# A change to a kernel

A Trainium2 kernel in Tile for eight cores. Each change is traced through the code before it is run; then its result is given, and at the end why.

## The inputs

From the reference program:

~~~python
kernel_name = 'mk_decoder_postln_d1_seqx_r4_3d5645'
~~~

The reference program's inputs, by name, type and shape, before any split over the cores:

~~~text
x: bfloat16 [8, 512, 256]
ctx_768: bfloat16 [8, 512, 192]
L0_attn_Wq: bfloat16 [256, 512]
L0_attn_Wk: bfloat16 [256, 512]
L0_attn_Wv: bfloat16 [256, 512]
L0_attn_Wo: bfloat16 [512, 256]
L0_attn_bo: bfloat16 [256]
L0_xattn_Wq: bfloat16 [256, 256]
L0_xattn_Wk: bfloat16 [192, 256]
L0_xattn_Wv: bfloat16 [192, 256]
L0_xattn_Wo: bfloat16 [256, 256]
L0_xattn_bo: bfloat16 [256]
L0_ffn_U1: bfloat16 [256, 64]
L0_ffn_V1: bfloat16 [64, 1024]
L0_ffn_b1: bfloat16 [1024]
L0_ffn_U2: bfloat16 [1024, 64]
L0_ffn_V2: bfloat16 [64, 256]
L0_ffn_b2: bfloat16 [256]
~~~

## The kernel

This version passes the check below.

~~~python
import concourse.bass as bass
import concourse.tile as tile
from concourse import mybir
from concourse.libnrt import PhysicalAddress, get_dma_mask_from_physical, logical_to_physical_core_id
from concourse.masks import make_identity
BF = mybir.dt.bfloat16
F32 = mybir.dt.float32
ACT = mybir.ActivationFunctionType
ALU = mybir.AluOpType
AX = mybir.AxisListType
ENG = mybir.EngineType
SYNC = mybir.DependencyInfo(mybir.DependencyClass.Sync, mybir.DependencyReason.DATA)
BODY = (ENG.PE, ENG.Activation, ENG.DVE, ENG.Pool, ENG.SP)
def input_shard_spec():
    b = ("core_a", "core_b", "hbm")
    return {"x": (b, None, None), "ctx_768": (b, None, None)}
def kernel(tc, ins, outs):
    nc = tc.nc
    out = outs[0]
    mm = nc.tensor.matmul
    with (
        tc.tile_pool(name="w", bufs=1) as wp,
        tc.tile_pool(name="s", bufs=2) as sp,
        tc.tile_pool(name="ps", bufs=1, space=bass.MemoryType.PSUM) as ps,
    ):
        def W(shape, name, dt=BF):
            return wp.tile(shape, dt, name=name)
        def S(shape, name, dt=BF, bufs=2):
            return sp.tile(shape, dt, name=name, bufs=bufs)
        five = ps.tile([128, 5, 512], F32, name="five")
        turn = [0]
        past, writer, reader = [], {}, {}
        tracked = [True]
        def touch(op, banks, write, also=()):
            if not tracked[0]:
                return
            ins = op.ins
            keep = [o for o, bs, w in past if (w or write) and not bs.isdisjoint(banks)] + [o.ins for o in also]
            for e in (ENG.PE, ENG.Activation, ENG.DVE):
                if e != ins.engine:
                    tc.declare_no_dep(ins, group=f"five {e}", keep=[o for o in keep if o.engine == e], reason="other bank")
            need = {}
            for b in banks:
                for o in (reader.get(b), None if write else writer.get(b)):
                    if o is not None:
                        need[o.name] = o
                if write:
                    writer[b] = ins
                    reader.pop(b, None)
                else:
                    reader[b] = ins
            for name in (n for n, o in need.items() if o.engine != ins.engine):
                tc.add_manual_dep(ins, name, SYNC, reason="same bank")
            tc.add_to_no_dep_group(f"five {ins.engine}", ins)
            past.append((ins, frozenset(banks), write))
        def big():
            turn[0] ^= 2
            return five[:, turn[0]:turn[0] + 2, :]
        def mid(shape, name, dt=F32):
            return ps.tile(shape, dt, name=name, tag="mid", bufs=3)
        ones = W([128, 128], "ones")
        nc.vector.memset(ones[:], 1.0)
        wide = ones[:].unsqueeze(1).to_broadcast([128, 4, 128])
        sel = W([128, 2], "sel")
        nc.vector.memset(sel[:], 0.0)
        nc.vector.memset(sel[0:64, 0:1], 1.0)
        nc.vector.memset(sel[64:128, 1:2], 1.0)
        zrow = W([1, 128], "zrow")
        nc.vector.memset(zrow[:], 0.0)
        ct = W([128, 4, 128], "ct")
        nc.vector.memset(ct[:], 0.0)
        pTs = [W([65, 128], f"pT{i}") for i in range(2)]
        qss = [W([65, 128], f"qs{i}") for i in range(4)]
        for b in pTs + qss:
            nc.vector.memset(b[64:65, :], 1.0)
        every = [W([128, 8, 256], f"every{t}") for t in range(4)]
        y3 = [W([128, 256], f"y3_{t}") for t in range(4)]
        xn = W([128, 4, 256], "xn")
        nc.sync.dma_start(out=xn[:], in_=ins["x"][0].rearrange("(t p) d -> p t d", p=128))
        def load(name, shape, rearr, eng, **kw):
            t = W(shape, name)
            eng.dma_start(out=t[:], in_=ins[name].rearrange(rearr, **kw))
            return t
        wk = load("L0_attn_Wk", [128, 2, 512], "(c p) h -> p c h", nc.sync, p=128)
        wv = load("L0_attn_Wv", [128, 2, 512], "(c p) h -> p c h", nc.sync, p=128)
        wq = load("L0_attn_Wq", [128, 2, 512], "(c p) h -> p c h", nc.sync, p=128)
        cn = W([128, 4, 192], "cn")
        nc.sync.dma_start(out=cn[:], in_=ins["ctx_768"][0].rearrange("(p t) d -> p t d", p=128))
        xwk = load("L0_xattn_Wk", [96, 2, 256], "(c p) h -> p c h", nc.sync, p=96)
        wo = load("L0_attn_Wo", [128, 4, 256], "(c p) h -> p c h", nc.sync, p=128)
        xwv = load("L0_xattn_Wv", [96, 2, 256], "(c p) h -> p c h", nc.sync, p=96)
        xwq = load("L0_xattn_Wq", [128, 2, 256], "(c p) h -> p c h", nc.sync, p=128)
        bo = W([128, 2, 256], "bo")
        nc.sync.dma_start(out=bo[:, 0, :], in_=ins["L0_attn_bo"][None, :].to_broadcast([128, 256]))
        nc.sync.dma_start(out=bo[:, 1, :], in_=ins["L0_xattn_bo"][None, :].to_broadcast([128, 256]))
        ident = W([128, 128], "ident")
        make_identity(nc, ident[:])
        ident = ident[:]
        mhalf = W([128, 1], "mhalf", F32)
        scr = W([128, 1], "scr", F32)
        nc.gpsimd.memset(mhalf[:], -0.5)
        nc.gpsimd.memset(scr[:], 1.0)
        nc.gpsimd.tensor_tensor(scr[:], scr[:], mhalf[:], ALU.pow)
        va = W([128, 4, 16, 17], "va")
        nc.gpsimd.memset(va[:], 1.0)
        u1 = W([128, 2, 128], "u1")
        nc.gpsimd.memset(u1[:], 0.0)
        u2 = W([128, 8, 128], "u2")
        nc.gpsimd.memset(u2[:], 0.0)
        xb = W([128, 4, 256], "xb", F32)
        nc.gpsimd.tensor_tensor(xb[:], xn[:], bo[:, 0:1, :].to_broadcast([128, 4, 256]), ALU.add)
        xwo = load("L0_xattn_Wo", [128, 2, 256], "(c p) h -> p c h", nc.gpsimd, p=128)
        nc.gpsimd.dma_start(out=u1[:, :, 0:64], in_=ins["L0_ffn_U1"].rearrange("(c p) h -> p c h", p=128))
        nc.gpsimd.dma_start(out=u2[:, :, 0:64], in_=ins["L0_ffn_U2"].rearrange("(c p) h -> p c h", p=128))
        v1 = W([65, 1024], "v1")
        nc.gpsimd.dma_start(out=v1[0:64, :], in_=ins["L0_ffn_V1"][:, :])
        nc.gpsimd.dma_start(out=v1[64:65, :], in_=ins["L0_ffn_b1"][None, :])
        v2 = W([65, 256], "v2")
        nc.gpsimd.dma_start(out=v2[0:64, :], in_=ins["L0_ffn_V2"][:, :])
        nc.gpsimd.dma_start(out=v2[64:65, :], in_=ins["L0_ffn_b2"][None, :])
        with tc.collective(replica_groups=[list(range(8))], shared_outs=[e[:] for e in every], sems=4) as cc:
            def send(t):
                for arm in tc.SwitchCoreId([ENG.Pool, ENG.SP], n=128):
                    rank = arm.logical % 8
                    root = logical_to_physical_core_id(arm.logical - rank)
                    pa = PhysicalAddress.from_phys(root)
                    mask = get_dma_mask_from_physical(arm.pa.phys, root)
                    cc.remote_dma(
                        every[t][:, rank, :], y3[t][:], remote_sem=cc.sems[t],
                        pid=pa.pnc, routing_id=pa.rid, dma_engine_mask=mask,
                    )
                    if rank == 0:
                        senders = [logical_to_physical_core_id(arm.logical + r) for r in range(8)]
                        total = sum(get_dma_mask_from_physical(p, root).bit_count() for p in senders)
                        cc.wait_inc(cc.sems[t], total, acquire=[every[t][:]])
                        nc.sync.dma_start(
                            out=out[:, t * 128:(t + 1) * 128, :].rearrange("r p d -> p r d"), in_=every[t][:]
                        )
            with tc.manual_schedule(engines={ENG.PE, ENG.Activation, ENG.DVE, ENG.Pool}):
                def idle(n):
                    for _ in range(n):
                        p = mid([128, 4, 128], "warm")
                        mm(p[:], ones[:], wide, start=True, stop=True)
                idle(6)
                masks = W([128, 8], "masks", F32)
                nc.vector.tensor_reduce(masks[:], ident.rearrange("p (h d) -> p h d", h=8), AX.X, ALU.add)
                maskb = W([128, 8], "maskb")
                nc.vector.tensor_copy(maskb[:], masks[:])
                xT = W([128, 2, 512], "xT")
                expk = W([128, 4, 512], "expk")
                eq = W([128, 4, 512], "eq")
                v = W([128, 4, 512], "v")
                for t in range(4):
                    p = mid([128, 2, 128], "xTp", BF)
                    for c in range(2):
                        nc.tensor.transpose(p[:, c, :], xn[:, t, c * 128:(c + 1) * 128], ident)
                    dst = xT[:, :, t * 128:(t + 1) * 128]
                    if t % 2:
                        nc.scalar.copy(dst, p[:])
                    else:
                        nc.vector.tensor_copy(dst, p[:])
                for t in range(4):
                    p = mid([128, 512], "kp")
                    for c in range(2):
                        mm(p[:], xT[:, c, t * 128:(t + 1) * 128], wk[:, c, :], start=c == 0, stop=c == 1)
                    nc.scalar.activation(expk[:, t, :], p[:], ACT.Exp)
                for tt in range(2):
                    p = big()
                    b0 = turn[0]
                    for i in range(2):
                        t = 2 * tt + i
                        for c in range(2):
                            touch(mm(p[:, i, :], xT[:, c, t * 128:(t + 1) * 128], wv[:, c, :], start=c == 0, stop=c == 1), {b0 + i}, True)
                    if tt:
                        touch(nc.vector.tensor_copy(v[:, 2:4, :], p), {b0, b0 + 1}, False)
                    else:
                        touch(nc.scalar.copy(v[:, 0:2, :], p), {b0, b0 + 1}, False)
                rk = W([128, 4], "rk", F32)
                def key_sums():
                    ksp = mid([128, 4], "ksp")
                    for j in range(4):
                        for t in range(4):
                            mm(ksp[:, j:j + 1], expk[:, t, j * 128:(j + 1) * 128], ones[:, 0:1], start=t == 0, stop=t == 3)
                    nc.vector.tensor_scalar(rk[:], ksp[:], 8.0, None, ALU.mult)
                    nc.vector.reciprocal(rk[:], rk[:])
                for j in range(4):
                    p = five[:, 4, :] if j == 3 else mid([128, 512], "qp")[:]
                    for c in range(2):
                        o = mm(p, wq[:, c, j * 128:(j + 1) * 128], xT[:, c, :], start=c == 0, stop=c == 1)
                        if j == 3:
                            touch(o, {4}, True)
                    o = nc.scalar.activation(eq[:, j, :], p, ACT.Exp)
                    if j == 3:
                        touch(o, {4}, False)
                key_sums()
                zr = W([128, 4, 8, 1], "zr")
                def contexts():
                    ctp = mid([128, 4, 128], "ctp")
                    for j in range(4):
                        for t in range(4):
                            sl = expk[:, t, j * 128:(j + 1) * 128]
                            mm(ctp[:, j, :], v[:, t, j * 128:(j + 1) * 128], sl, start=t == 0, stop=t == 3)
                    nc.vector.tensor_copy(ct[0:64, :, 0:64], ctp[0:64, :, 0:64])
                    nc.vector.tensor_copy(ct[64:128, :, 64:128], ctp[64:128, :, 64:128])
                def query_sums():
                    zp = mid([128, 4, 8], "zp")
                    for t in range(4):
                        for j in range(4):
                            mm(zp[:, t, 2 * j:2 * j + 2], eq[:, j, t * 128:(t + 1) * 128], sel[:], start=True, stop=True)
                    with nc.allow_low_precision("bf16 normaliser"):
                        nc.vector.reciprocal(zr[:, 0:2].rearrange("p t h o -> p t (h o)"), zp[:, 0:2])
                        nc.vector.reciprocal(zr[:, 2:4].rearrange("p t h o -> p t (h o)"), zp[:, 2:4])
                contexts()
                query_sums()
                qn = W([128, 4, 4, 128], "qn")
                def queries_mm(t):
                    p = mid([128, 4, 128], "rp")
                    for h in range(8):
                        half = slice(64 * (h % 2), 64 * (h % 2) + 64)
                        mm(p[half, h // 2, :], zr[:, t, h, :].to_broadcast([128, 64]), ident, start=True, stop=True)
                    return p
                def queries(t, p):
                    nc.vector.tensor_tensor(qn[:, t], eq[:, :, t * 128:(t + 1) * 128], p[:], ALU.mult)
                cT = W([96, 2, 512], "cT")
                kT = [W([128, 512], f"kT{c}") for c in range(2)]
                kz = [[W([128, 512], f"kz{g}_{c}") for c in range(2)] for g in range(8)]
                def keys():
                    p = big()
                    for c in range(2):
                        for d in range(2):
                            touch(mm(p[:, c, :], xwk[:, d, c * 128:(c + 1) * 128], cT[:, d, :], start=d == 0, stop=d == 1), {turn[0] + c}, True)
                    for c in range(2):
                        touch(nc.scalar.copy(kT[c][:], p[:, c, :]), {turn[0] + c}, False)
                def spread(pair, c):
                    for g in (2 * pair, 2 * pair + 1):
                        nc.vector.tensor_scalar(kz[g][c][:], kT[c][:], masks[:, g:g + 1], None, ALU.mult)
                def values_mm(t):
                    p = mid([128, 16, 16], "vxp")
                    for d in range(2):
                        mm(p[:].rearrange("p h d -> p (h d)"), cT[:, d, t * 128:(t + 1) * 128], xwv[:, d, :], start=d == 0, stop=d == 1)
                    nc.scalar.copy(va[:, t, :, 0:16], p[:])
                def stats(yp, banks=None):
                    st = S([128, 6], "st", F32, 3)
                    o = nc.vector.bn_stats(st[:], yp)
                    if banks:
                        touch(o, banks, False)
                    mv = S([128, 2], "mv", F32, 3)
                    nc.vector.bn_aggr(mv[:], st[:])
                    rs = S([128, 1], "rs", F32, 3)
                    ve = S([128, 1], "ve", F32, 3)
                    nc.vector.tensor_scalar(ve[:], mv[:, 1:2], 1e-5, None, ALU.add)
                    nc.gpsimd.tensor_tensor(rs[:], ve[:], mhalf[:], ALU.pow)
                    return mv, rs
                def norm(dst, yp, mv, rs, banks=None):
                    o = nc.vector.tensor_scalar(dst, yp, mv[:, 0:1], rs[:], ALU.subtract, ALU.mult)
                    if banks:
                        touch(o, banks, False)
                def transpose256(dst, src):
                    p = mid([128, 2, 128], "tp", BF)
                    for c in range(2):
                        nc.tensor.transpose(p[:, c, :], src[:, c * 128:(c + 1) * 128], ident)
                    nc.vector.tensor_copy(dst, p[:])
                x1T = W([128, 4, 2, 128], "x1T")
                qT = W([128, 2, 512], "qT")
                cws = [W([128, 256], f"cw{j}") for j in range(4)]
                scaled = []
                y1s, mvs, x1s, x1b = {}, {}, {}, {}
                def residual1():
                    yp = five[:, 4, 0:256]
                    touch(mm(yp, ones[0:1, :], bo[0:1, 0, :], start=True, stop=False), {4}, True)
                    for c in range(2):
                        touch(mm(yp[:, c * 128:(c + 1) * 128], xT[:, c, 0:128], ident, start=False, stop=False), {4}, True)
                    y1s[0] = yp
                def attend_mm(t):
                    if t:
                        y1s[t] = mid([128, 256], "yp")[:]
                    for j in range(4):
                        o = mm(y1s[t], qn[:, t, j, :], cws[j][:], start=t > 0 and j == 0, stop=j == 3)
                        if not t:
                            touch(o, {4}, True, scaled)
                def attend_sum(t):
                    if t:
                        yp = y1s[t]
                        y1s[t] = S([128, 256], "y1", F32, 4)[:]
                        nc.vector.tensor_tensor(y1s[t], yp, xb[:, t, :], ALU.add)
                    mvs[t] = stats(y1s[t], None if t else {4})
                def attend(t):
                    attend_mm(t)
                    attend_sum(t)
                def attend_norm(t):
                    x1s[t] = S([128, 256], "x1", BF, 4)
                    norm(x1s[t][:], y1s[t], *mvs[t], None if t else {4})
                    x1b[t] = S([128, 256], "x1b", F32, 4)
                    nc.gpsimd.tensor_tensor(x1b[t][:], x1s[t][:], bo[:, 1, :], ALU.add)
                def prefix(t):
                    transpose256(x1T[:, t], x1s[t][:])
                    yield 2
                    p = mid([128, 2, 128], "qTp")
                    for c in range(2):
                        for d in range(2):
                            mm(p[:, c, :], xwq[:, d, c * 128:(c + 1) * 128], x1T[:, t, d, :], start=d == 0, stop=d == 1)
                    nc.vector.tensor_copy(qT[:, :, t * 128:(t + 1) * 128], p[:])
                    yield 1
                ops = {}
                def score(i, b, shift=None):
                    t, s = divmod(i, 8)
                    c, pair = divmod(s, 4)
                    p = five[:, (2 * i + b) % 5, :]
                    if shift is not None:
                        rows = shift[:].unsqueeze(1).to_broadcast([16, 4, 128])
                        mm(p.rearrange("p (m n) -> p m n", m=4), pick[:, 2 * s + b, :], rows, start=True, stop=False)
                    for mc in range(4):
                        ms = slice(mc * 128, (mc + 1) * 128)
                        o = mm(p[:, ms], kz[2 * pair + b][c][:, ms], qT[:, c, t * 128:(t + 1) * 128], start=shift is None, stop=shift is None or mc == 3)
                        touch(o, {(2 * i + b) % 5}, True)
                def expo(i):
                    P = S([128, 2, 512], "P", BF, 4)
                    lo = min(2 * i % 5, (2 * i + 1) % 5)
                    src = five[:, 0:5:4, :] if 2 * i % 5 == 4 else five[:, lo:lo + 2, :]
                    touch(nc.scalar.activation(P[:], src, ACT.Exp, scale=0.25), {2 * i % 5, (2 * i + 1) % 5}, False)
                    return P
                def weigh(i, P):
                    t, s = divmod(i, 8)
                    if s == 0:
                        ops[t] = mid([128, 16, 17], "op")
                    for b in range(2):
                        h = 2 * s + b
                        k = 1 - b if 2 * i % 5 == 4 else b
                        for mc in range(4):
                            mm(ops[t][:, h, :], P[:, k, mc * 128:(mc + 1) * 128], va[:, mc, h, :], start=mc == 0, stop=mc == 3)
                hs = [W([128, 1024], f"h{t}", F32) for t in range(3)]
                gs = [W([128, 1024], f"g{t}") for t in range(4)]
                x2s = [W([128, 256], f"x2_{t}") for t in range(4)]
                x2Ts = [W([128, 2, 128], f"x2T{t}") for t in range(4)]
                q2s, y3s = {}, {}
                def weighted(t):
                    rec = S([128, 16, 1], "rec", F32)
                    nc.vector.reciprocal(rec[:], ops[t][:, :, 16:17])
                    on = S([128, 256], "on")
                    nc.vector.tensor_tensor(on[:].rearrange("p (h d) -> p h d", h=16), ops[t][:, :, 0:16], rec[:].to_broadcast([128, 16, 16]), ALU.mult)
                    return on
                def suffix(t):
                    on = weighted(t)
                    yield 2
                    oT = S([128, 2, 128], "oT")
                    transpose256(oT[:], on[:])
                    yield 1
                    yp = mid([128, 256], "y2p")
                    for c in range(2):
                        mm(yp[:], oT[:, c, :], xwo[:, c, :], start=c == 0, stop=c == 1)
                    y2 = S([128, 256], "y2", F32)
                    nc.vector.tensor_tensor(y2[:], yp[:], x1b[t][:], ALU.add)
                    st = stats(y2[:])
                    yield 4
                    norm(x2s[t][:], y2[:], *st)
                    yield 2
                    transpose256(x2Ts[t][:], x2s[t][:])
                    yield 2
                    pp = mid([128, 128], "pp")
                    for c in range(2):
                        mm(pp[:], u1[:, c, :], x2Ts[t][:, c, :], start=c == 0, stop=c == 1)
                    pT = pTs[t % 2]
                    nc.vector.tensor_copy(pT[0:64, :], pp[0:64, :])
                    yield 2
                    for half in range(2):
                        hp = mid([128, 512], "hp")
                        for f in range(4):
                            mm(hp[:, f * 128:(f + 1) * 128], v1[:, (4 * half + f) * 128:(4 * half + f + 1) * 128], pT[:], start=True, stop=True)
                        nc.vector.tensor_copy(hs[t][:, half * 512:(half + 1) * 512], hp[:])
                        yield 1
                def gate(t):
                    nc.scalar.activation(gs[t][:], hs[t][:], ACT.Gelu_apprx_tanh)
                def narrow_mm(t, fs):
                    for f in fs:
                        mm(q2s[t][:], u2[:, f, :], gs[t][:, f * 128:(f + 1) * 128], start=f == 0, stop=f == 7)
                def narrow(t):
                    q2s[t] = mid([128, 128], "fq")
                    narrow_mm(t, range(8))
                def residual3(t, yp):
                    o = [mm(yp, zrow[:], bo[0:1, 1, :], start=True, stop=False)]
                    for c in range(2):
                        o.append(mm(yp[:, c * 128:(c + 1) * 128], x2Ts[t][:, c, :], ident, start=False, stop=False))
                    if t < 3:
                        for k in o:
                            touch(k, {t}, True)
                    y3s[t] = yp
                def widen(t):
                    o = mm(y3s[t], qss[t][:], v2[:], start=False, stop=True)
                    if t < 3:
                        touch(o, {t}, True)
                def finish(t):
                    norm(y3[t][:], y3s[t], *mvs[t], {t} if t < 3 else None)
                chk = W([128, 128], "chk", F32)
                ok = W([128, 164], "ok")
                bad = W([1, 1], "bad", mybir.dt.int32)
                top = W([128, 36], "top")
                ksq = [W([128, 512], f"ksq{c}") for c in range(2)]
                def check_keys():
                    p = mid([128, 8, 8], "kk")
                    for c in range(2):
                        for m in range(4):
                            mm(p[:, 4 * c + m, :], ksq[c][:, m * 128:(m + 1) * 128], maskb[:], start=True, stop=True)
                    nc.vector.tensor_copy(chk[:, 0:64], p[:].rearrange("p a b -> p (a b)"))
                qsqs = [W([128, 2, 128], f"qsq{t}") for t in range(4)]
                def squares(src, dst):
                    for a, b in zip(src, dst):
                        nc.gpsimd.tensor_tensor(b[:], a[:], a[:], ALU.mult)
                def square_queries(t):
                    sl = qT[:, :, t * 128:(t + 1) * 128]
                    nc.gpsimd.tensor_tensor(qsqs[t][:], sl, sl, ALU.mult)
                def check_queries(ts):
                    p = mid([128, 3, 2, 8], "qq")
                    for k, t in enumerate(ts):
                        for c in range(2):
                            mm(p[:, k, c, :], qsqs[t][:, c, :], maskb[:], start=True, stop=True)
                    n = len(ts)
                    dst = chk[:, 64 + 16 * ts[0]:64 + 16 * (ts[0] + n)]
                    nc.vector.tensor_copy(dst, p[:, 0:n].rearrange("p k a b -> p (k a b)"))
                def check_sums():
                    for val, a, n in ((rk[:], 0, 4), (zr[:].rearrange("p t h o -> p (t h o)"), 4, 32)):
                        nc.gpsimd.tensor_scalar(top[:, a:a + n], val, 1e25, None, ALU.is_le)
                        nc.gpsimd.tensor_scalar(ok[:, a:a + n], val, 1e-30, None, ALU.is_ge)
                    nc.gpsimd.tensor_tensor(ok[:, 0:36], ok[:, 0:36], top[:], ALU.mult)
                def check_all():
                    nc.gpsimd.tensor_scalar(ok[:, 36:164], chk[:], 289.0, None, ALU.is_le)
                def verdict():
                    p = mid([1, 164], "cnt")
                    mm(p[:], ones[:, 0:1], ok[:], start=True, stop=True)
                    cnt = W([1, 1], "cnt", F32)
                    nc.vector.tensor_reduce(cnt[:], p[:], AX.X, ALU.add)
                    nc.vector.tensor_scalar(bad[:], cnt[:], 128 * 164 - 0.5, None, ALU.is_lt)
                pick = W([16, 16, 128], "pick")
                pick2 = W([8, 8, 64], "pick2")
                nkT = W([4, 128], "nkT")
                nkB = W([4, 4, 128], "nkB")
                nqT = W([8, 512], "nqT")
                def negT(dst, mx, n):
                    neg = S([128, 16], "neg")
                    nc.vector.tensor_scalar(neg[:, 0:n], mx, -1.0, None, ALU.mult)
                    p = mid([16, 128], "negp", BF)
                    nc.tensor.transpose(p[0:n, :], neg[:, 0:n], ident)
                    nc.vector.tensor_copy(dst, p[0:n, :])
                def shifted():
                    nc.vector.tensor_copy(pick[:], ident[0:16, 0:16].unsqueeze(2).to_broadcast([16, 16, 128]))
                    nc.vector.tensor_copy(pick2[:], ident[0:8, 0:8].unsqueeze(2).to_broadcast([8, 8, 64]))
                    kmx = S([128, 4], "kmx", F32)
                    for j in range(4):
                        p = mid([128, 512], "kp")
                        for c in range(2):
                            mm(p[:], wk[:, c, j * 128:(j + 1) * 128], xT[:, c, :], start=c == 0, stop=c == 1)
                        nc.vector.tensor_reduce(kmx[:, j:j + 1], p[:], AX.X, ALU.max)
                    negT(nkT[:], kmx[:], 4)
                    diag = ident[0:4, 0:4].unsqueeze(2).to_broadcast([4, 4, 128])
                    nc.vector.tensor_tensor(nkB[:], nkT[:].unsqueeze(1).to_broadcast([4, 4, 128]), diag, ALU.mult)
                    for t in range(4):
                        ts = slice(t * 128, (t + 1) * 128)
                        p = mid([128, 512], "kp")
                        mm(p[:], ones[0:4, :], nkB[:].rearrange("k j p -> k (j p)"), start=True, stop=False)
                        for c in range(2):
                            mm(p[:], xT[:, c, ts], wk[:, c, :], start=False, stop=c == 1)
                        nc.scalar.activation(expk[:, t, :], p[:], ACT.Exp)
                        p = mid([128, 512], "qp")
                        for c in range(2):
                            mm(p[:], xT[:, c, ts], wq[:, c, :], start=c == 0, stop=c == 1)
                        qmx = S([128, 8], "qmx", F32)
                        nc.vector.tensor_reduce(qmx[:], p[:].rearrange("p (h d) -> p h d", h=8), AX.X, ALU.max)
                        negT(nqT[:, ts], qmx[:], 8)
                    for j in range(4):
                        p = mid([128, 512], "qp")
                        mm(p[:], pick2[:, 2 * j:2 * j + 2, :].rearrange("p h d -> p (h d)"), nqT[:], start=True, stop=False)
                        for c in range(2):
                            mm(p[:], wq[:, c, j * 128:(j + 1) * 128], xT[:, c, :], start=False, stop=c == 1)
                        nc.scalar.activation(eq[:, j, :], p[:], ACT.Exp)
                    key_sums()
                    contexts()
                    query_sums()
                    for j in range(4):
                        p = mid([128, 256], "cwp")
                        mm(p[:], ct[:, j, :], wo[:, j, :], start=True, stop=True)
                        nc.vector.tensor_scalar(cws[j][:], p[:], rk[:, j:j + 1], None, ALU.mult)
                    residual1()
                    for t in range(4):
                        queries(t, queries_mm(t))
                        attend(t)
                        attend_norm(t)
                        for _ in prefix(t):
                            pass
                        smx = S([128, 16], "smx", F32)
                        for s in range(8):
                            c, pair = divmod(s, 4)
                            p = big()
                            for b in range(2):
                                mm(p[:, b, :], qT[:, c, t * 128:(t + 1) * 128], kz[2 * pair + b][c][:], start=True, stop=True)
                            nc.vector.tensor_reduce(smx[:, 2 * s:2 * s + 2], p, AX.X, ALU.max)
                        shift = S([16, 128], "shift")
                        negT(shift[:], smx[:], 16)
                        for i in range(8 * t, 8 * t + 8):
                            for b in range(2):
                                score(i, b, shift)
                            weigh(i, expo(i))
                        if t < 3:
                            for _ in suffix(t):
                                pass
                work = []
                clock = [0]
                def advance():
                    for item in reversed(list(work)):
                        if item[1] <= clock[0]:
                            n = next(item[0], None)
                            if n is None:
                                work.remove(item)
                            else:
                                item[1] = clock[0] + n
                    clock[0] += 1
                pt = mid([96, 2, 512], "cTp", BF)
                for c in range(2):
                    for t in range(4):
                        nc.tensor.transpose(pt[:, c, t * 128:(t + 1) * 128], cn[:, t, c * 96:(c + 1) * 96], ident)
                p = big()
                p3 = mid([128, 256], "cwp3")
                for j in range(4):
                    dst = p3[:] if j == 3 else p[:, j // 2, (j % 2) * 256:(j % 2 + 1) * 256]
                    o = mm(dst, ct[:, j, :], wo[:, j, :], start=True, stop=True)
                    if j < 3:
                        touch(o, {turn[0] + j // 2}, True)
                r0 = queries_mm(0)
                for j in range(3):
                    scaled.append(nc.scalar.mul(cws[j][:], p[:, j // 2, (j % 2) * 256:(j % 2 + 1) * 256], rk[:, j:j + 1]))
                    touch(scaled[-1], {turn[0] + j // 2}, False)
                nc.vector.tensor_scalar(cws[3][:], p3[:], rk[:, 3:4], None, ALU.mult)
                queries(0, r0)
                residual1()
                attend_mm(0)
                nc.vector.tensor_copy(cT[:], pt[:])
                keys()
                attend_sum(0)
                r1 = queries_mm(1)
                queries(1, r1)
                for t in range(2):
                    values_mm(t)
                attend_norm(0)
                squares(kT, ksq)
                spread(0, 0)
                attend_mm(1)
                pre = prefix(0)
                next(pre)
                values_mm(2)
                spread(1, 0)
                next(pre)
                values_mm(3)
                spread(2, 0)
                spread(3, 0)
                for i in range(2):
                    for b in range(2):
                        score(i, b)
                score(2, 0)
                flag = []
                steps = {
                    0: lambda: (spread(0, 1), attend_sum(1)),
                    1: lambda: spread(1, 1),
                    2: lambda: (spread(2, 1), attend_norm(1)),
                    3: lambda: (spread(3, 1), work.append([prefix(1), clock[0]])),
                    4: lambda: queries(2, queries_mm(2)),
                    5: lambda: attend(2),
                    6: lambda: check_keys(),
                    7: lambda: attend_norm(2),
                    8: lambda: work.append([prefix(2), clock[0]]),
                    10: lambda: (queries(3, queries_mm(3)), square_queries(0)),
                    11: lambda: square_queries(1),
                    12: lambda: attend(3),
                    13: lambda: square_queries(2),
                    14: lambda: check_sums(),
                    15: lambda: attend_norm(3),
                    17: lambda: check_queries([0, 1, 2]),
                    18: lambda: work.append([prefix(3), clock[0]]),
                    20: lambda: square_queries(3),
                    22: lambda: check_queries([3]),
                    23: lambda: check_all(),
                    25: lambda: verdict(),
                    27: lambda: flag.append(nc.values_load(bad[0:1, 0:1], engines=BODY, min_val=0, max_val=1)),
                }
                for i in range(32):
                    t, s = divmod(i, 8)
                    P = expo(i)
                    if i + 2 < 32:
                        score(i + 2, 1)
                    if i + 3 < 32:
                        score(i + 3, 0)
                    if i in steps:
                        steps[i]()
                    advance()
                    weigh(i, P)
                    if s == 7 and t < 3:
                        g = suffix(t)
                        work.append([g, clock[0] + next(g)])
                    advance()
                def tail(on):
                    for t in range(3):
                        gate(t)
                    y2p = mid([128, 256], "y2p")
                    mm(y2p[:], ones[0:1, :], bo[0:1, 1, :], start=True, stop=False)
                    for c in range(2):
                        mm(y2p[:, c * 128:(c + 1) * 128], x1T[:, 3, c, :], ident, start=False, stop=False)
                    idle(2)
                    oT = S([128, 2, 128], "oT")
                    transpose256(oT[:], on[:])
                    residual3(0, five[:, 0, 0:256])
                    for c in range(2):
                        mm(y2p[:], oT[:, c, :], xwo[:, c, :], start=False, stop=c == 1)
                    residual3(1, five[:, 1, 0:256])
                    st = stats(y2p[:])
                    narrow(0)
                    nc.vector.tensor_copy(qss[0][0:64, :], q2s[0][0:64, :])
                    norm(x2s[3][:], y2p[:], *st)
                    narrow(1)
                    widen(0)
                    nc.scalar.copy(qss[1][0:64, :], q2s[1][0:64, :])
                    idle(1)
                    narrow(2)
                    transpose256(x2Ts[3][:], x2s[3][:])
                    widen(1)
                    nc.scalar.copy(qss[2][0:64, :], q2s[2][0:64, :])
                    pp = mid([128, 128], "pp")
                    for c in range(2):
                        mm(pp[:], u1[:, c, :], x2Ts[3][:, c, :], start=c == 0, stop=c == 1)
                    nc.vector.tensor_copy(pTs[1][0:64, :], pp[0:64, :])
                    mvs[0] = stats(y3s[0], {0})
                    residual3(2, five[:, 2, 0:256])
                    for half in range(2):
                        hp = five[:, 3 + half, :]
                        for f in range(4):
                            touch(mm(hp[:, f * 128:(f + 1) * 128], v1[:, (4 * half + f) * 128:(4 * half + f + 1) * 128], pTs[1][:], start=True, stop=True), {3 + half}, True)
                        touch(nc.scalar.activation(gs[3][:, half * 512:(half + 1) * 512], hp, ACT.Gelu_apprx_tanh), {3 + half}, False)
                    mvs[1] = stats(y3s[1], {1})
                    finish(0)
                    send(0)
                    widen(2)
                    y3p = mid([128, 256], "y3p")
                    residual3(3, y3p[:])
                    q2s[3] = mid([128, 128], "fq")
                    narrow_mm(3, range(4))
                    idle(1)
                    mvs[2] = stats(y3s[2], {2})
                    finish(1)
                    send(1)
                    narrow_mm(3, range(4, 8))
                    nc.vector.tensor_copy(qss[3][0:64, :], q2s[3][0:64, :])
                    widen(3)
                    finish(2)
                    mvs[3] = stats(y3s[3])
                    send(2)
                    finish(3)
                    send(3)
                assert not work
                on = weighted(3)
                with tc.If(flag[0] == 1, preferred_fallthrough_block=False) as safe:
                    tracked[0] = False
                    shifted()
                    tail(weighted(3))
                    tracked[0] = True
                with safe.Else():
                    tail(on)
~~~

## The check

Each version is built for the chip and then run in the instruction-level simulator with its race detector on. The run must end, and the outputs must be finite and agree with the reference within bounds. A version can fail by a data race, a semaphore race, a deadlock, NaN or inf, wrong values, a read of memory that it has not written, or a refusal by the build. The simulator fills memory that was never written with NaN and refuses most reads of bytes that still belong to an earlier tile. Tile gives a tile its slot at its first write; tiles of one tag take their slots in the order in which the code first writes them, while other ready work may be reordered; a deadlock over slots is found when the kernel is built.

## Change 1, to the kernel above

~~~diff
--- before.py
+++ after.py
@@ -10,6 +10,7 @@
 AX = mybir.AxisListType
 ENG = mybir.EngineType
 SYNC = mybir.DependencyInfo(mybir.DependencyClass.Sync, mybir.DependencyReason.DATA)
+SPOT = (4, 2, 3)
 BODY = (ENG.PE, ENG.Activation, ENG.DVE, ENG.Pool, ENG.SP)
 def input_shard_spec():
     b = ("core_a", "core_b", "hbm")
@@ -69,7 +70,7 @@
         nc.vector.memset(zrow[:], 0.0)
         ct = W([128, 4, 128], "ct")
         nc.vector.memset(ct[:], 0.0)
-        pTs = [W([65, 128], f"pT{i}") for i in range(2)]
+        pTs = [W([65, 128], f"pT{i}") for i in range(4)]
         qss = [W([65, 128], f"qs{i}") for i in range(4)]
         for b in pTs + qss:
             nc.vector.memset(b[64:65, :], 1.0)
@@ -328,7 +329,6 @@
                         k = 1 - b if 2 * i % 5 == 4 else b
                         for mc in range(4):
                             mm(ops[t][:, h, :], P[:, k, mc * 128:(mc + 1) * 128], va[:, mc, h, :], start=mc == 0, stop=mc == 3)
-                hs = [W([128, 1024], f"h{t}", F32) for t in range(3)]
                 gs = [W([128, 1024], f"g{t}") for t in range(4)]
                 x2s = [W([128, 256], f"x2_{t}") for t in range(4)]
                 x2Ts = [W([128, 2, 128], f"x2T{t}") for t in range(4)]
@@ -341,10 +341,10 @@
                     return on
                 def suffix(t):
                     on = weighted(t)
-                    yield 2
+                    yield 3
                     oT = S([128, 2, 128], "oT")
                     transpose256(oT[:], on[:])
-                    yield 1
+                    yield 2
                     yp = mid([128, 256], "y2p")
                     for c in range(2):
                         mm(yp[:], oT[:, c, :], xwo[:, c, :], start=c == 0, stop=c == 1)
@@ -353,43 +353,53 @@
                     st = stats(y2[:])
                     yield 4
                     norm(x2s[t][:], y2[:], *st)
-                    yield 2
+                    yield 3
                     transpose256(x2Ts[t][:], x2s[t][:])
-                    yield 2
+                    yield 1
+                    lower(t)
+                def lower(t):
                     pp = mid([128, 128], "pp")
                     for c in range(2):
                         mm(pp[:], u1[:, c, :], x2Ts[t][:, c, :], start=c == 0, stop=c == 1)
-                    pT = pTs[t % 2]
-                    nc.vector.tensor_copy(pT[0:64, :], pp[0:64, :])
-                    yield 2
-                    for half in range(2):
-                        hp = mid([128, 512], "hp")
-                        for f in range(4):
-                            mm(hp[:, f * 128:(f + 1) * 128], v1[:, (4 * half + f) * 128:(4 * half + f + 1) * 128], pT[:], start=True, stop=True)
-                        nc.vector.tensor_copy(hs[t][:, half * 512:(half + 1) * 512], hp[:])
-                        yield 1
-                def gate(t):
-                    nc.scalar.activation(gs[t][:], hs[t][:], ACT.Gelu_apprx_tanh)
+                    nc.vector.tensor_copy(pTs[t][0:64, :], pp[0:64, :])
+                def gated_mm(t, b):
+                    for f in range(8):
+                        k = b + f // 4
+                        dst = five[:, k, (f % 4) * 128:(f % 4 + 1) * 128]
+                        touch(mm(dst, v1[:, f * 128:(f + 1) * 128], pTs[t][:], start=True, stop=True), {k}, True)
+                def gate(t, b, n=2):
+                    src = five[:, b:b + n, :]
+                    lo = (b % 2) * 512 if n == 1 else 0
+                    dst = gs[t][:, lo:lo + 512 * n].rearrange("p (k f) -> p k f", k=n)
+                    touch(nc.scalar.activation(dst, src, ACT.Gelu_apprx_tanh), set(range(b, b + n)), False)
+                y2p = five[:, 4, 0:256]
+                def residual2():
+                    touch(mm(y2p, ones[0:1, :], bo[0:1, 1, :], start=True, stop=False), {4}, True)
+                    for c in range(2):
+                        touch(mm(y2p[:, c * 128:(c + 1) * 128], x1T[:, 3, c, :], ident, start=False, stop=False), {4}, True)
                 def narrow_mm(t, fs):
                     for f in fs:
                         mm(q2s[t][:], u2[:, f, :], gs[t][:, f * 128:(f + 1) * 128], start=f == 0, stop=f == 7)
                 def narrow(t):
                     q2s[t] = mid([128, 128], "fq")
                     narrow_mm(t, range(8))
-                def residual3(t, yp):
+                def residual3(t):
+                    yp = five[:, SPOT[t], 0:256] if t < 3 else mid([128, 256], "y3p")[:]
                     o = [mm(yp, zrow[:], bo[0:1, 1, :], start=True, stop=False)]
                     for c in range(2):
                         o.append(mm(yp[:, c * 128:(c + 1) * 128], x2Ts[t][:, c, :], ident, start=False, stop=False))
                     if t < 3:
                         for k in o:
-                            touch(k, {t}, True)
+                            touch(k, {SPOT[t]}, True)
                     y3s[t] = yp
                 def widen(t):
                     o = mm(y3s[t], qss[t][:], v2[:], start=False, stop=True)
                     if t < 3:
-                        touch(o, {t}, True)
+                        touch(o, {SPOT[t]}, True)
+                def last_stats(t):
+                    mvs[t] = stats(y3s[t], {SPOT[t]} if t < 3 else None)
                 def finish(t):
-                    norm(y3[t][:], y3s[t], *mvs[t], {t} if t < 3 else None)
+                    norm(y3[t][:], y3s[t], *mvs[t], {SPOT[t]} if t < 3 else None)
                 chk = W([128, 128], "chk", F32)
                 ok = W([128, 164], "ok")
                 bad = W([1, 1], "bad", mybir.dt.int32)
@@ -557,27 +567,24 @@
                 flag = []
                 steps = {
                     0: lambda: (spread(0, 1), attend_sum(1)),
-                    1: lambda: spread(1, 1),
-                    2: lambda: (spread(2, 1), attend_norm(1)),
-                    3: lambda: (spread(3, 1), work.append([prefix(1), clock[0]])),
-                    4: lambda: queries(2, queries_mm(2)),
-                    5: lambda: attend(2),
-                    6: lambda: check_keys(),
-                    7: lambda: attend_norm(2),
+                    1: lambda: (spread(1, 1), attend_norm(1)),
+                    2: lambda: (spread(2, 1), work.append([prefix(1), clock[0]])),
+                    3: lambda: (spread(3, 1), queries(2, queries_mm(2))),
+                    4: lambda: attend(2),
+                    6: lambda: (attend_norm(2), queries(3, queries_mm(3))),
+                    7: lambda: check_keys(),
                     8: lambda: work.append([prefix(2), clock[0]]),
-                    10: lambda: (queries(3, queries_mm(3)), square_queries(0)),
-                    11: lambda: square_queries(1),
-                    12: lambda: attend(3),
-                    13: lambda: square_queries(2),
-                    14: lambda: check_sums(),
-                    15: lambda: attend_norm(3),
+                    9: lambda: attend(3),
+                    12: lambda: attend_norm(3),
+                    13: lambda: (square_queries(0), square_queries(1)),
+                    14: lambda: square_queries(2),
+                    15: lambda: check_sums(),
+                    16: lambda: work.append([prefix(3), clock[0]]),
                     17: lambda: check_queries([0, 1, 2]),
-                    18: lambda: work.append([prefix(3), clock[0]]),
-                    20: lambda: square_queries(3),
-                    22: lambda: check_queries([3]),
-                    23: lambda: check_all(),
-                    25: lambda: verdict(),
-                    27: lambda: flag.append(nc.values_load(bad[0:1, 0:1], engines=BODY, min_val=0, max_val=1)),
+                    18: lambda: square_queries(3),
+                    21: lambda: (check_queries([3]), check_all()),
+                    23: lambda: verdict(),
+                    25: lambda: flag.append(nc.values_load(bad[0:1, 0:1], engines=BODY, min_val=0, max_val=1)),
                 }
                 for i in range(32):
                     t, s = divmod(i, 8)
@@ -588,66 +595,64 @@
                         score(i + 3, 0)
                     if i in steps:
                         steps[i]()
+                    if i == 31:
+                        gated_mm(0, 0)
+                        residual2()
                     advance()
                     weigh(i, P)
                     if s == 7 and t < 3:
                         g = suffix(t)
                         work.append([g, clock[0] + next(g)])
                     advance()
-                def tail(on):
-                    for t in range(3):
-                        gate(t)
-                    y2p = mid([128, 256], "y2p")
-                    mm(y2p[:], ones[0:1, :], bo[0:1, 1, :], start=True, stop=False)
-                    for c in range(2):
-                        mm(y2p[:, c * 128:(c + 1) * 128], x1T[:, 3, c, :], ident, start=False, stop=False)
-                    idle(2)
+                def tail(on, redo):
+                    if redo:
+                        gated_mm(0, 0)
+                        residual2()
+                    gate(0, 0)
+                    gated_mm(1, 2)
+                    gate(1, 2)
                     oT = S([128, 2, 128], "oT")
                     transpose256(oT[:], on[:])
-                    residual3(0, five[:, 0, 0:256])
-                    for c in range(2):
-                        mm(y2p[:], oT[:, c, :], xwo[:, c, :], start=False, stop=c == 1)
-                    residual3(1, five[:, 1, 0:256])
-                    st = stats(y2p[:])
+                    for c in range(2):
+                        touch(mm(y2p, oT[:, c, :], xwo[:, c, :], start=False, stop=c == 1), {4}, True)
+                    st = stats(y2p, {4})
+                    gated_mm(2, 0)
+                    gate(2, 0)
                     narrow(0)
                     nc.vector.tensor_copy(qss[0][0:64, :], q2s[0][0:64, :])
-                    norm(x2s[3][:], y2p[:], *st)
+                    norm(x2s[3][:], y2p, *st, {4})
                     narrow(1)
+                    nc.scalar.copy(qss[1][0:64, :], q2s[1][0:64, :])
+                    residual3(1)
+                    idle(1)
+                    transpose256(x2Ts[3][:], x2s[3][:])
+                    residual3(0)
                     widen(0)
-                    nc.scalar.copy(qss[1][0:64, :], q2s[1][0:64, :])
-                    idle(1)
                     narrow(2)
-                    transpose256(x2Ts[3][:], x2s[3][:])
+                    nc.scalar.copy(qss[2][0:64, :], q2s[2][0:64, :])
                     widen(1)
-                    nc.scalar.copy(qss[2][0:64, :], q2s[2][0:64, :])
-                    pp = mid([128, 128], "pp")
-                    for c in range(2):
-                        mm(pp[:], u1[:, c, :], x2Ts[3][:, c, :], start=c == 0, stop=c == 1)
-                    nc.vector.tensor_copy(pTs[1][0:64, :], pp[0:64, :])
-                    mvs[0] = stats(y3s[0], {0})
-                    residual3(2, five[:, 2, 0:256])
-                    for half in range(2):
-                        hp = five[:, 3 + half, :]
-                        for f in range(4):
-                            touch(mm(hp[:, f * 128:(f + 1) * 128], v1[:, (4 * half + f) * 128:(4 * half + f + 1) * 128], pTs[1][:], start=True, stop=True), {3 + half}, True)
-                        touch(nc.scalar.activation(gs[3][:, half * 512:(half + 1) * 512], hp, ACT.Gelu_apprx_tanh), {3 + half}, False)
-                    mvs[1] = stats(y3s[1], {1})
+                    lower(3)
+                    last_stats(0)
+                    residual3(2)
+                    gated_mm(3, 0)
+                    gate(3, 0, 1)
+                    gate(3, 1, 1)
+                    widen(2)
+                    last_stats(1)
                     finish(0)
                     send(0)
-                    widen(2)
-                    y3p = mid([128, 256], "y3p")
-                    residual3(3, y3p[:])
+                    residual3(3)
                     q2s[3] = mid([128, 128], "fq")
                     narrow_mm(3, range(4))
                     idle(1)
-                    mvs[2] = stats(y3s[2], {2})
+                    last_stats(2)
                     finish(1)
                     send(1)
                     narrow_mm(3, range(4, 8))
                     nc.vector.tensor_copy(qss[3][0:64, :], q2s[3][0:64, :])
                     widen(3)
                     finish(2)
-                    mvs[3] = stats(y3s[3])
+                    last_stats(3)
                     send(2)
                     finish(3)
                     send(3)
@@ -656,7 +661,7 @@
                 with tc.If(flag[0] == 1, preferred_fallthrough_block=False) as safe:
                     tracked[0] = False
                     shifted()
-                    tail(weighted(3))
+                    tail(weighted(3), True)
                     tracked[0] = True
                 with safe.Else():
-                    tail(on)
+                    tail(on, False)
~~~

### Trace

1. The diff, in order:
   - `SPOT = (4, 2, 3)` gives the `five` bank of the final residual for t = 0, 1, 2 (formerly 0, 1, 2).
   - `pTs` grows from two tiles to four.
   - `hs` (three [128, 1024] F32 tiles) goes, so gelu input stays in PSUM.
   - `suffix` has new yields and ends in `lower(t)`. `gated_mm`, a banked `gate` and `residual2` (bank 4) are new.
   - `residual3`, `widen`, `last_stats` and `finish` use `SPOT[t]`.
   - `steps` is rescheduled.
   - At `i == 31`, `gated_mm(0, 0)` and `residual2()` are issued before the branch.
   - `tail` is reordered and takes `redo`.

2. Does each piece of queued work finish before use, and does `assert not work` hold?
   - `advance` runs at clocks 2i and 2i+1. `suffix(2)` is appended at i=23 with clock 47, due at 50.
   - Its transpose runs at 50, the output product at 52, the norm at 56, the second transpose at 59, and `lower(2)` at 60, which is i=30. There the generator returns and is removed.
   - `suffix(0)` starts at clock 15 and reaches `lower(0)` at 28.
   - `prefix(3)`, appended at step 16, runs at 32 and 34 and is gone by 35.
   - The list is empty at the assert.

3. Do the moved steps read data already written?
   - `score(8, 0)` is traced at i=5. `prefix(1)` is queued at step 2 and writes `qT` for t=1 at clock 6, i=3.
   - `score(16, 0)` is at i=13 and `prefix(2)` writes at i=9. `score(24, 0)` is at i=21 and `prefix(3)` writes at i=17.
   - `attend(2)` (step 4) follows `queries(2, ...)` (step 3), and `attend(3)` (9) follows `queries(3, ...)` (6). Norms come at 1, 6 and 12, each after its sums.
   - `score(4, 0)` at i=1 needs `spread(0, 1)`, placed at step 0.
   - `square_queries(3)` at 18 follows the `qT` write at 17. `check_all` at 21 follows `check_queries([3])` in the same lambda, `verdict` is at 23 and the load at 25.
   - All producers precede their readers in trace order.

4. Is the early `gated_mm(0, 0)` safe on banks 0 and 1?
   - `expo(30)` reads 60%5=0 and 61%5=1. `expo(31)` reads banks 2 and 3, and the last bank 4 score is score 59, read by `expo(29)`.
   - At i=31 the score guards `i + 2 < 32` and `i + 3 < 32` are false.
   - In `touch`, a write takes `reader.get(b)`: `expo(30)` for banks 0 and 1 and `expo(29)` for bank 4, both ACT against PE, so `tc.add_manual_dep` orders them.
   - `pTs[0]` was written at clock 28, its row 64 by the initial memset over all four tiles. `x1T[:, 3]` was written by `prefix(3)`.
   - The early writes have both their data and their bank.

5. Does the bank 4 accumulation survive across the branch?
   - `residual2` opens with `start=True` over columns 0:256, then adds `x1T`; the Else tail adds `oT` times `xwo`, with `stop` on c=1.
   - The Trainium skill's PSUM page says a first matmul clears bits over its whole bank and quadrants, so another start in bank 4 would ruin the sum. Between them, `gated_mm(1, 2)` writes banks 2 and 3 only, and the transposes write `mid`.
   - In the If branch the scores overwrite bank 4, but `redo` issues `gated_mm(0, 0)` and `residual2` again with fresh starts.
   - The Else path gets a whole sum, with the bias added once.

6. Banks in the tail, one by one:
   - Banks 0, 1: `gate(0, 0)` waits for their PE writer. `gated_mm(2, 0)` takes that ACT reader, `gate(2, 0)` reads, and `gated_mm(3, 0)` takes that reader. `gate(3, 0, 1)` and `gate(3, 1, 1)` write columns 0:512 and 512:1024.
   - Banks 2, 3: `gated_mm(1, 2)` takes `expo(31)`, and `gate(1, 2)` reads. `residual3(1)` in bank 2 and `residual3(2)` in bank 3 take that reader. DVE statistics follow `widen`.
   - Bank 4: `stats(y2p, {4})` and `norm(..., {4})` are DVE reads; `residual3(0)` takes the norm as last reader.
   - Could a single stored reader lose another engine's read? No bank has two reading engines between PE writes, and a second read would add the first as a dependence. No unordered pair is left.

7. `residual3` calls `touch` after all its three matmuls exist. Does the first still get its reader? `touch(k, ...)` runs over `o` in order, so the first takes `reader.get(b)`, and PE runs its matmuls in program order, as the skill's PSUM page states. Closed.

8. Can the branch break dependences? In the If branch `tracked` is False, so the operations stay out of the groups and ordinary tracking applies. In the Else, `writer[0]` names a matmul before the branch; the dependence points backwards and is issued on either path. `past` holds no If-branch operation, but that branch is exclusive with the Else. Nothing dangles.

9. Slots of tag `mid`, three buffers.
   - `ops[t]` holds one from i=8t until `weighted(t)`. Each other tile but `warm`, which nothing reads, is read by instructions traced soon after. At step 6 the live tiles are `ops[0]` and `rp`.
   - In the tail, `fq`, `pp` and `tp` are each copied out before the next two are needed; `y3p` and the last `fq` overlap with one `warm`, three in all. Its release needs only PE.
   - At most three `mid` tiles are live at once, every release here depends on instructions traced earlier, and engines under `manual_schedule` keep trace order, so likely no cycle forms here.
   - `mv` and `rs` have three buffers: in the tail mvs 0 and 1 are live, `finish(0)` frees one, then mv 2; at most two or three.

10. Values and legality.
   - `gate` with n=2 maps bank k to columns 512k, matching `k = b + f // 4`. Source and destination are [128, 2, 512].
   - The skill's PSUM page allows ScalarE reads of PSUM. Each matmul that the tail issues into `five` writes 128 or 256 columns inside one bank.
   - `qss[1]` and `qss[2]` are copied before `widen(1)` and `widen(2)`; `qss[0]` before `widen(0)`.
   - `lower(3)` writes `pTs[3]` after the transpose into `x2Ts[3]`, and before `gated_mm(3, 0)`. SBUF use falls by 12 KiB per partition, less 512 bytes.

11. No fault was met. The riskiest new access is the pre-branch accumulation into bank 4 finished inside the Else; it is closed by the `redo` calls for the If branch and by the absence of any other bank 4 write on the Else path. The forecast is a pass, with residual doubt over dependences crossing the branch.

Verdict before the run: it passes the check (chance of passing: 83 in 100).

### Result

The version passed the check.

## Why change 1 passed

A near version deadlocked:

~~~text
concourse.bass_interp.DeadlockException: Deadlock detected!
Tile warm_2827 (needed by I-2828, InstMatmult from kernel.py::144) is waiting for a slot of tag 'mid' of pool 'ps' (bufs=3); all of that tag's slots are held by fq_2822, y2p_1320, y3p_2818.
If the tiles on a line above must be live at the same time, raise bufs= for their tag or give some of them another tag.
Core 0, ins I-2999, InstMatmult from kernel.py::381 deadlocked waiting for instruction I-2828, InstMatmult from kernel.py::144 to start in instruction I-2999
Core 0, ins I-3000, InstMatmult from kernel.py::381 deadlocked waiting for instruction I-2999, InstMatmult from kernel.py::381 to start in instruction I-3000
[cut]
~~~

From that version to this one:

~~~diff
--- before.py
+++ after.py
@@ -373,8 +373,9 @@
                     dst = gs[t][:, lo:lo + 512 * n].rearrange("p (k f) -> p k f", k=n)
                     touch(nc.scalar.activation(dst, src, ACT.Gelu_apprx_tanh), set(range(b, b + n)), False)
-                def residual2(y2p):
-                    mm(y2p[:], ones[0:1, :], bo[0:1, 1, :], start=True, stop=False)
-                    for c in range(2):
-                        mm(y2p[:, c * 128:(c + 1) * 128], x1T[:, 3, c, :], ident, start=False, stop=False)
+                y2p = five[:, 4, 0:256]
+                def residual2():
+                    touch(mm(y2p, ones[0:1, :], bo[0:1, 1, :], start=True, stop=False), {4}, True)
+                    for c in range(2):
+                        touch(mm(y2p[:, c * 128:(c + 1) * 128], x1T[:, 3, c, :], ident, start=False, stop=False), {4}, True)
                 def narrow_mm(t, fs):
                     for f in fs:
@@ -597,6 +598,5 @@
                     if i == 31:
                         gated_mm(0, 0)
-                        y2p = mid([128, 256], "y2p")
-                        residual2(y2p)
+                        residual2()
                     advance()
                     weigh(i, P)
@@ -605,8 +605,8 @@
                         work.append([g, clock[0] + next(g)])
                     advance()
-                def tail(on, y2p, redo):
+                def tail(on, redo):
                     if redo:
                         gated_mm(0, 0)
-                        residual2(y2p)
+                        residual2()
                     gate(0, 0)
                     gated_mm(1, 2)
@@ -614,19 +614,19 @@
                     oT = S([128, 2, 128], "oT")
                     transpose256(oT[:], on[:])
-                    residual3(0)
-                    for c in range(2):
-                        mm(y2p[:], oT[:, c, :], xwo[:, c, :], start=False, stop=c == 1)
-                    st = stats(y2p[:])
+                    for c in range(2):
+                        touch(mm(y2p, oT[:, c, :], xwo[:, c, :], start=False, stop=c == 1), {4}, True)
+                    st = stats(y2p, {4})
                     gated_mm(2, 0)
                     gate(2, 0)
                     narrow(0)
                     nc.vector.tensor_copy(qss[0][0:64, :], q2s[0][0:64, :])
-                    norm(x2s[3][:], y2p[:], *st)
+                    norm(x2s[3][:], y2p, *st, {4})
                     narrow(1)
                     nc.scalar.copy(qss[1][0:64, :], q2s[1][0:64, :])
-                    widen(0)
                     residual3(1)
                     idle(1)
                     transpose256(x2Ts[3][:], x2s[3][:])
+                    residual3(0)
+                    widen(0)
                     narrow(2)
                     nc.scalar.copy(qss[2][0:64, :], q2s[2][0:64, :])
@@ -662,6 +662,6 @@
                     tracked[0] = False
                     shifted()
-                    tail(weighted(3), y2p, True)
+                    tail(weighted(3), True)
                     tracked[0] = True
                 with safe.Else():
-                    tail(on, y2p, False)
+                    tail(on, False)
~~~

The place most likely to break is the end of `tail`. There `residual3(3)` takes a `mid` slot for `y3p`, `q2s[3]` takes another for `fq`, and `idle(1)` needs a third for `warm`. `mid` has `bufs=3`, so nothing else may hold a slot then.

The near version broke this. It made `y2p = mid([128, 256], "y2p")` at `i == 31`, before the branch, and both arms used it. Its message names exactly `fq_2822`, `y2p_1320` and `y3p_2818` as holders, with `warm_2827` waiting. In `tail`, the last reader of `y2p` is `norm(x2s[3][:], ...)`, traced well before `y3p`, yet the slot was still held. So the release likely lies after the join of the two arms; the message does not say so, nor which arm it met.

`y2p = five[:, 4, 0:256]` prevents this: no `mid` slot is live into the arms. `ops[3]` crosses none either, since `on = weighted(3)` reads it before the If.

The price is bank 4, which `SPOT[0]` also uses. `residual3(0)` now stands after the norm, and in the Else arm `touch` makes its first matmul wait for that DVE reader; in the If arm `touch` returns at once and ordinary tracking must order the pair. `redo` issues `residual2` again in the If arm. The deciding rule, three slots for the tag `mid`, is in the code and the message.

On a chip. No chip run of this version is shown, and a pass in the simulator leaves that open.

The trace in hindsight. The forecast was right. Step 9 decided it: its count of `y3p`, the last `fq` and one `warm` is exactly three, but it never says why `y2p` is not a fourth, nor considers a tile held across the If.

Step 11 is false in "the absence of any other bank 4 write on the Else path": `residual3(0)` makes three matmuls there and `widen(0)` one more. They follow `norm(x2s[3][:], y2p, *st, {4})`, and step 6 itself names that order.

The clocks in steps 2 and 3, the banks in step 4 and the 12288 less 512 bytes in step 10 recount correctly. Step 8 rests on a guess about tracking across branches; the pass settles that doubt for the simulator only, and only for the arm that the run took, which the result does not name.

To carry over. When a change makes a pooled tile before an If and uses it in both arms, count it as holding its slot throughout both arms and add it to the tag's peak there.
